# A change to a kernel

A Trainium2 kernel in raw Bass. Each change is traced through the code before it is run; then its result is given, and at the end why.

## The inputs

From the reference program:

~~~python
kernel_name = 'mk_prb_d1_jaxref_r8_9901a1'
~~~

The reference program's inputs, by name, type and shape:

~~~text
L0_attn_x: float32 [2, 512, 256]
L0_attn_Wq: float32 [256, 256]
L0_attn_Wk: float32 [256, 64]
L0_attn_Wv: float32 [256, 64]
L0_attn_Wo: float32 [256, 256]
L0_ffn_SU_ug: float32 [256]
L0_ffn_SU_dp: float32 [1024]
L0_ffn_Wscale_ug: float32 [2048]
L0_ffn_Wscale_dp: float32 [256]
L0_ffn_W_up: float32 [1024, 256]
L0_ffn_W_gate: float32 [1024, 256]
L0_ffn_W_down: float32 [256, 1024]
~~~

## The kernel

This version passes the check below. Parts that the changes do not touch are left out, as marked.

~~~python
from contextlib import ExitStack
import concourse.bass as bass
from concourse import mybir
ALU = mybir.AluOpType
ACT = mybir.ActivationFunctionType
AX = mybir.AxisListType
F32 = mybir.dt.float32
F32R = mybir.dt.float32r
BF16 = mybir.dt.bfloat16
P = 128
B, S, E = 2, 512, 256
TOK = B * S
NH, NKV = 16, 4
D = E // NH
R = NH // NKV
F = 1024
KE = E // P
KF = F // P
C = S // P
T = TOK // P
NG = B * NKV
# ... lines 22 to 24 left out
Q_PART = (0, 0, 0, 1, 1, 2)
K_PART = (0, 1, 2, 0, 1, 0)
# ... lines 27 to 46 stand in the diff
            return c.enter_context(nc.sbuf_tensor(name, shape, dt))
        def sem(name):
            return ctx.enter_context(nc.semaphore(name))
        q_stack = sb("q_stack", [P, B * NH, S], BF16)
        k_stack = sb("k_stack", [P, NG, S], BF16)
        v_ones = sb("v_ones", [P, B, C, NKV, 32], F32)
        cst_sb = sb("cst_sb", [P, 3, P], F32)
        ident = cst_sb[:, 0, :]
# ... lines 55 to 62 left out
        s_up = sb("s_up", [P, KF], F32)
        s_dp = sb("s_dp", [P, KE], F32)
        half = sb("half", [P, C], F32)
        stats = sb("stats", [P, T, 6], F32)
        mv = sb("mv", [P, T, 2], F32)
        var_eps = sb("var_eps", [P, T], F32)
        rstd = sb("rstd", [P, T], F32)
        rowmax = sb("rowmax", [P, NG, C, R], F32)
# ... lines 71 to 77 stand in the diff
            xh = sb("xh", [P, KE, TOK // 2], F32R, c)
            xl = sb("xl", [P, KE, TOK // 2], F32R, c)
            xh1 = sb("xh1", [P, KE, TOK // 2], F32R, c)
            xl1 = sb("xl1", [P, KE, TOK // 2], F32R, c)
# ... lines 82 to 89 stand in the diff
            vT = sb("vT", [P, B, S], F32, c)
            wqkv_sb = sb("wqkv_sb", [P, KE, 3 * P], F32, c)
            wqkv_h = sb("wqkv_h", [P, KE, 3 * P], F32R, c)
# ... lines 93 to 95 left out
            wgu_l = sb("wgu_l", [P, KE, 2 * F], F32R, c)
            fh = sb("fh", [P, KE, TOK], F32R, c)
            fl = sb("fl", [P, KE, TOK], F32R, c)
            silu = sb("silu", [P, 2, S], F32, c)
# ... lines 100 to 112 stand in the diff
        ld_wgu = [sem(f"ld_wgu{i}") for i in range(GU_RING)]
        ld_wo, ld_xT = sem("ld_wo"), sem("ld_xT")
# ... lines 115 to 121 stand in the diff
        filled = sem("filled")
        stat_done = sem("stat_done")
# ... lines 124 to 126 left out
        xh_done, xl_done = sem("xh_done"), sem("xl_done")
        wqkv_hi, wqkv_lo = sem("wqkv_hi"), sem("wqkv_lo")
        wgu_hi, wgu_lo = sem("wgu_hi"), sem("wgu_lo")
        tile_done = sem("tile_done")
        tile_first = sem("tile_first")
        tile_rest = sem("tile_rest")
        part_m, part_l = sem("part_m"), sem("part_l")
        vT_done = sem("vT_done")
        v_turned = sem("v_turned")
        v_ready = sem("v_ready")
        s_done = sem("s_done")
        max_done = sem("max_done")
        negmax_done = sem("negmax_done")
        negmaxT_done = sem("negmaxT_done")
# ... lines 141 to 147 stand in the diff
        pv_done = sem("pv_done")
        oT_out = sem("oT_out")
        o_turned = sem("o_turned")
        recip_done, o_done = sem("recip_done"), sem("o_done")
        down_done = sem("down_done")
        acc_done = sem("acc_done")
        wo_hi, wo_lo = sem("wo_hi"), sem("wo_lo")
        ot_done = sem("ot_done")
        oh_done, ol_done = sem("oh_done"), sem("ol_done")
        attn_done = sem("attn_done")
        y_done = sem("y_done")
        block = ctx.enter_context(nc.Block())
        def toks(b):
            return slice(b * S, (b + 1) * S)
        @block.sync
        def _(sp):
# ... lines 164 to 171 stand in the diff
                    sp.wait_ge(wgu_hi, n - GU_RING + 1)
                    sp.wait_ge(wgu_lo, n - GU_RING + 1)
                sp.dma_start(wgu_sb[:, n % GU_RING, :, :],
# ... lines 175 to 181 stand in the diff
                sp.wait_ge(part_m, j + 1)
                sp.wait_ge(part_l, j + 1)
                rows = slice(0, 64 if what == "kv" else P)
                sp.dma_start(parts_dram[j, rows], part[rows, j, :, :]).then_inc(st_parts[j], 16)
            def load_stack(j):
                b, what = TILES[STACKED[j]]
# ... lines 188 to 211 left out
            for g in range(NG):
                sp.wait_ge(negmaxT_done, g + 1)
                for p in range(2):
                    sp.dma_start(q_stack[MAX_ROW + p:MAX_ROW + p + 1, g * R:(g + 1) * R, :],
                                 negmaxT[p * R:(p + 1) * R, g % 2, :]).then_inc(st_max[g], 16)
            sp.wait_ge(h_done, len(FFN))
            sp.dma_start(acc[:, :, :], xT.rearrange("(k p) n -> p k n", p=P)).then_inc(ld_xT, 16)
            sp.dma_start(wo_sb[:, :, :], wo.rearrange("(k p) n -> p k n", p=P)).then_inc(ld_wo, 16)
# ... lines 220 to 235 stand in the diff
                                   ALU.pow).then_inc(rstd_done, 1)
                if b == 0:
                    pool.wait_ge(wqkv_hi, 1)
                    pool.wait_ge(ld_wqkv, 16)
                    pool.tensor_tensor(wqkv_l[:, :, :], wqkv_sb[:, :, :], wqkv_h[:, :, :].bitcast(F32),
                                       ALU.subtract).then_inc(wqkv_lo, 1)
            def gate_up_lo(n):
# ... lines 243 to 245 left out
                pool.tensor_tensor(wgu_l[:, :, cols], wgu_sb[:, n % GU_RING, :, :],
                                   wgu_h[:, :, cols].bitcast(F32), ALU.subtract).then_inc(wgu_lo, 1)
            def hadamard_stage(s):
                src, dst = (wd_b, wd_a) if s % 2 else (wd_a, wd_b)
# ... lines 250 to 262 stand in the diff
            hadamard_stage(1)
# ... lines 264 to 269 stand in the diff
                u = probs[:, g % 2, k, :]
                if k < 2:
# ... lines 272 to 276 left out
                    v, pattern = u.rearrange("p (h q) -> p h q", h=4)[:, :, 0:P], [[0, 4], [1, P]]
                pool.affine_select(out=v, in_=v, pattern=pattern, compare_op=ALU.is_ge, fill=0.0, base=0,
# ... lines 279 to 284 stand in the diff
            act.copy(ident_bf[:, :], ident).then_inc(consts_cast, 1)
            act.copy(mask_bf[:, :], cst_sb[:, 2, :]).then_inc(consts_cast, 1)
            def gate_up_hi(n):
                act.wait_ge(ld_wgu[n % GU_RING], 16 * (n // GU_RING + 1))
                act.copy(wgu_h[:, :, n * 2 * P:(n + 1) * 2 * P],
# ... lines 290 to 300 stand in the diff
                j = STACKED.index(i)
                if what == "kv":
                    act.copy(vT[64:P, b, :], ps[64:P, :]).then_inc(vT_done, 1)
                    act.copy(part[0:64, j, 0, :], ps[0:64, :]).then_inc(tile_first, 1)
                else:
                    act.copy(part[:, j, 0, :], ps).then_inc(tile_first, 1)
            def mid_part(i):
                if TILES[i][1][0] == "f":
                    return
                j = STACKED.index(i)
# ... lines 311 to 353 stand in the diff
                for t in range(b * C, (b + 1) * C):
                    dve.wait_ge(ld_x[t // 2], 16)
                    ins = dve.bn_stats(stats[:, t, :], x_sb[:, t, :])
                ins.then_inc(stat_done, 1)
                dve.wait_ge(stat_done, 3 * b + 1)
                for t in range(b * C, (b + 1) * C):
                    ins = dve.bn_aggr(mv[:, t, :], stats[:, t, :])
                ins.then_inc(stat_done, 1)
                dve.wait_ge(stat_done, 3 * b + 2)
                dve.tensor_scalar(var_eps[:, b * C:(b + 1) * C], mv[:, b * C:(b + 1) * C, 1], EPS, None,
                                  ALU.add).then_inc(stat_done, 1)
            def normalise(b):
                dve.wait_ge(rstd_done, b + 1)
                for t in range(b * C, (b + 1) * C):
                    dve.tensor_scalar(x_sb[:, t, :], x_sb[:, t, :], mv[:, t, 0:1], rstd[:, t:t + 1],
# ... lines 369 to 380 stand in the diff
                                      ALU.subtract).then_inc(tile_rest, 1)
                    return
                j = STACKED.index(i)
                rows = slice(0, 64 if what == "kv" else P)
                if j >= 2:
                    dve.wait_ge(part_l, j - 1)
                dve.tensor_tensor(rest[rows, j % 2, :], ps[rows, :], part[rows, j, 0, :],
                                  ALU.subtract).then_inc(tile_rest, 1)
            def low_part(i):
                if TILES[i][1][0] == "f":
                    return
                j = STACKED.index(i)
                rows = slice(0, 64 if TILES[i][1] == "kv" else P)
                dve.wait_ge(part_m, j + 1)
                dve.tensor_tensor(part[rows, j, 2, :], rest[rows, j % 2, :], part[rows, j, 1, :],
                                  ALU.subtract).then_inc(part_l, 1)
            def v_out(b):
# ... lines 398 to 404 stand in the diff
            dve.wait_ge(ld_vec, 16)
            for k in range(KE):
                for m in range(KE):
                    dve.tensor_scalar(had[:, k, m * P:(m + 1) * P], cst_sb[:, 1, :], su_ug[:, k:k + 1],
                                      -1.0 if k and m else 1.0, ALU.mult, ALU.mult).then_inc(had_ready, 1)
# ... lines 410 to 412 left out
            x_lo(0, 1)
            normalise(1)
            dve.tensor_scalar(s_gate[:, :], s_gate_raw, 1.0 / 16, None, ALU.mult).then_inc(scales_ready, 1)
# ... lines 416 to 432 stand in the diff
                dve.wait_ge(s_done, i + 1)
                u = bank[:, 2 * (i % 2):2 * (i % 2) + 2, :]
# ... lines 435 to 452 left out
            def negated_max(g):
                dve.wait_ge(max_done, NS * (g + 1))
                dve.tensor_scalar(negmax[:, g, :, 0, :], rowmax[:, g, :, :], -1.0, None,
                                  ALU.mult).then_inc(negmax_done, 1)
                dve.wait_ge(negmax_done, 2 * g + 1)
# ... lines 458 to 471 stand in the diff
                    if k == 2 and 2 * g + AHEAD < len(FFN):
                        gated(2 * g + AHEAD)
                negated_max(g)
                if 2 * g + AHEAD + 1 < len(FFN):
# ... lines 476 to 590 stand in the diff
                    pe.wait_ge(wgu_lo, n + 1)
                    if u >= 2:
# ... lines 593 to 606 stand in the diff
                    ins = pe.transpose(out.bitcast(BF16)[0:2 * R, c * P:(c + 1) * P],
                                       negmax[:, g, c, :, :].rearrange("p a r -> p (a r)"), ident_bf[:, :])
                return ins
            def scores(g, k):
                b, kv = divmod(g, NKV)
                i = g * NS + k
                c, heads = S_UNITS[k]
                n = P * (c + 1)
                if i >= 2:
                    pe.wait_ge(max_done, i - 1)
                if k == 0:
                    pe.wait_ge(ld_stack[3 * b], 16 * TERMS)
                    pe.wait_ge(ld_stack[3 * b + 1 + kv // 2], 16 * TERMS)
                if k == MT_UNIT and g:
                    turn_max(g - 1, bank[:, 2 * (i % 2) + 1, :])
                u = bank[:, 2 * (i % 2):2 * (i % 2) + 2, :].rearrange("p u n -> p (u n)")
                for a, r in enumerate(heads):
                    at = a * (n if c < 2 else S)
                    pe.matmul(u[:, at:at + n], q_stack[0:MAX_ROW, g * R + r, c * P:(c + 1) * P],
                              k_stack[0:MAX_ROW, g, 0:n], start=True, stop=False)
# ... lines 627 to 659 stand in the diff
                    blocks = [(2 * (k - 2) + a, j, a * S + at) for a in range(2) for j, at in ((3, 0), (1, P))]
                else:
                    blocks = [(a, 2, a * 2 * P) for a in range(R)]
                for r, j, at in blocks:
                    ins = pe.matmul(u[:, at:at + S - j * P], k_stack[0:STACK, g, j * P:(j + 1) * P],
                                    q_stack[0:STACK, g * R + r, j * P:S], start=True, stop=True)
                ins.then_inc(t_done, 1)
# ... lines 667 to 740 stand in the diff
    import concourse.bacc as bacc
# ... lines 742 to 748 left out
    hadamard = np.array([[1.0]], np.float32)
    while hadamard.shape[0] < P:
        hadamard = np.block([[hadamard, hadamard], [hadamard, -hadamard]])
# ... lines 752 to 765 left out
    ins = [nc.dram_tensor(f"in_{name}", a.shape, mybir.dt.from_np(a.dtype), kind="ExternalInput").ap()
           for name, a in arrays.items()]
# ... lines 768 to 772 left out
~~~

## The check

Each version is built for the chip and then run in the instruction-level simulator with its race detector on. The run must end, and the outputs must be finite and agree with the reference within bounds. A version can fail by a data race, a semaphore race, a deadlock, NaN or inf, wrong values, a read of memory that it has not written, or a refusal by the build. The simulator fills memory that was never written with NaN and refuses most reads of bytes that still belong to an earlier tile.

## Change 1, to the kernel above

~~~diff
--- before.py
+++ after.py
@@ -27,20 +27,36 @@
 TERMS = len(Q_PART)
 MAX_ROW = TERMS * D
 STACK = MAX_ROW + 2
+PV_ORDER = (0, 1, 3, 2)
 TILES = [(b, what) for b in range(B) for what in ("kv", "q0", "q1", "f0", "f1")]
+TILE_BANK = (4, 5, 6, 7, 1, 0, 1, 2, 3, 0)
 STACKED = [i for i, (b, what) in enumerate(TILES) if what[0] != "f"]
-TRANSFORMED = [i for i, (b, what) in enumerate(TILES) if what[0] == "f"]
+TURN_BANK = ((0, 1), (2, 3))
+V_BANK = (0, 1)
+HAD_BANK = (2, 3, 6, 7)
+OPENING = [("T", 0), ("H", 0), (0,), (1,), ("T", 1), (2,), ("V", 0), (3,), (4,), ("F", 0), (5,), (6,),
+           ("F", 1), (7,), (8,), ("F", 2), (9,), ("V", 1), ("F", 3)]
+AHEAD = sum(step[0] == "F" for step in OPENING)
 S_UNITS = [(3, (0, 1)), (3, (2, 3)), (0, (0, 1, 2, 3)), (1, (0, 1, 2, 3)), (2, (0, 1)), (2, (2, 3))]
 NS = len(S_UNITS)
 MT_UNIT = 2
 NT = 5
 FFN = [(b, n) for b in range(B) for n in range(KF)]
-AHEAD = 2
+EARLY = 2
+H_RING = 4
+SLOTS = (NG - EARLY) * NT
+PAUSE = 3 * KF
 GU_RING = 4
-def psum_tile(i):
-    return 4 + i % 4
 def ffn_bank(u):
-    return 6 - 2 * (u % 2)
+    return 4 + 2 * (u % 2)
+def t_bank(i):
+    return 4 + 2 * (i % 2)
+def split_after(slot):
+    if slot % 3 == 0 and 0 < slot < PAUSE:
+        return slot // 3 + H_RING - 1
+    return {PAUSE + 1: KF + H_RING - 1, PAUSE + 4: KF + H_RING}.get(slot)
+def last_split():
+    return max(split_after(s) or 0 for s in range(SLOTS))
 def block_kernel(nc, x, xT, wqkv, wgu, wd, wo, vec, cst, yT, parts_dram):
     with ExitStack() as ctx:
         def sb(name, shape, dt, c=ctx):
@@ -71,7 +87,6 @@
         negmax = sb("negmax", [P, NG, C, 2, R], BF16)
         negmaxT = sb("negmaxT", [2 * R, 2, S], BF16)
         recip = sb("recip", [P, C, R], F32)
-        wd_a = sb("wd_a", [P, KF, E], F32)
         wd_b = sb("wd_b", [P, KF, E], F32)
         h_sb = [sb("h_b0", [P, KF, S], F32), None]
         with ExitStack() as c:
@@ -82,8 +97,11 @@
         xh, xl = [xh, xh1], [xl, xl1]
         h_sb[1] = sb("h_b1", [P, KF, S], F32)
         with ExitStack() as c:
+            wd_a = sb("wd_a", [P, KF, E], F32, c)
+        w2_h = sb("w2_h", [P, KF, E], F32R)
+        with ExitStack() as c:
             x_sb = sb("x_sb", [P, T, E], F32, c)
-        w2 = sb("w2", [P, KF, E], F32)
+        w2_l = sb("w2_l", [P, KF, E], F32R)
         with ExitStack() as c:
             part = sb("part", [P, len(STACKED), 3, S], BF16, c)
             rest = sb("rest", [P, 2, S], F32, c)
@@ -100,13 +118,16 @@
         probs = sb("probs", [P, 2, NT, 2 * S], F32)
         acc = sb("acc", [P, KE, TOK], F32)
         o_sb = sb("o_sb", [P, T, E], F32)
-        oT_sb = sb("oT_sb", [P, 2, S], F32)
+        with ExitStack() as c:
+            oT_sb = sb("oT_sb", [P, 2, S], F32, c)
+        out_sb = sb("out_sb", [P, 2, S], F32)
+        h_hi = sb("h_hi", [P, H_RING, S], F32R)
+        h_lo = sb("h_lo", [P, H_RING, S], F32R)
         oh = sb("oh", [P, KE, TOK], F32R)
         ol = sb("ol", [P, KE, TOK], F32R)
         wo_sb = sb("wo_sb", [P, KE, E], F32)
         wo_h = sb("wo_h", [P, KE, E], F32R)
         wo_l = sb("wo_l", [P, KE, E], F32R)
-        out_sb = sb("out_sb", [P, B * KE, S], F32)
         bank = ctx.enter_context(nc.psum_tensor("bank", [P, 8, S], F32))
         ld_x = [sem(f"ld_x{i}") for i in range(4)]
         ld_cst, ld_vec, ld_wqkv, ld_wd = sem("ld_cst"), sem("ld_vec"), sem("ld_wqkv"), sem("ld_wd")
@@ -115,7 +136,7 @@
         st_parts = [sem(f"st_parts{j}") for j in range(len(STACKED))]
         ld_stack = [sem(f"ld_stack{j}") for j in range(len(STACKED))]
         st_max = [sem(f"st_max{g}") for g in range(NG)]
-        st_y = sem("st_y")
+        st_y = [sem(f"st_y{i}") for i in range(B * KE)]
         consts_cast = sem("consts_cast")
         scales_ready = sem("scales_ready")
         had_ready = sem("had_ready")
@@ -141,7 +162,10 @@
         gate_done, up_done = sem("gate_done"), sem("up_done")
         silu_done, h_done = sem("silu_done"), sem("h_done")
         stage_done = sem("stage_done")
-        w2_made, w2_ready = sem("w2_made"), sem("w2_ready")
+        had_made, had_out = sem("had_made"), sem("had_out")
+        w2_hi, w2_lo = sem("w2_hi"), sem("w2_lo")
+        h_hi_done, h_lo_done = sem("h_hi_done"), sem("h_lo_done")
+        h_used = sem("h_used")
         t_done = sem("t_done")
         exp_done = sem("exp_done")
         probs_masked = sem("probs_masked")
@@ -164,8 +188,9 @@
             x_t = x.rearrange("(t p) e -> p t e", p=P)
             for i in range(4):
                 sp.dma_start(x_sb[:, 2 * i:2 * i + 2, :], x_t[:, 2 * i:2 * i + 2, :]).then_inc(ld_x[i], 16)
+            sp.dma_start(wqkv_sb[:, :, :], wqkv.rearrange("(k p) n -> p k n", p=P)).then_inc(ld_wqkv, 16)
+            sp.dma_start(wd_b[:, :, :], wd.rearrange("(k p) n -> p k n", p=P)).then_inc(ld_wd, 16)
             sp.dma_start(vec_sb[:, :], vec).then_inc(ld_vec, 16)
-            sp.dma_start(wqkv_sb[:, :, :], wqkv.rearrange("(k p) n -> p k n", p=P)).then_inc(ld_wqkv, 16)
             wgu_t = wgu.rearrange("(k p) n -> p k n", p=P)
             def load_gate_up(n):
                 if n >= GU_RING:
@@ -175,7 +200,6 @@
                              wgu_t[:, :, n * 2 * P:(n + 1) * 2 * P]).then_inc(ld_wgu[n % GU_RING], 16)
             for n in range(GU_RING):
                 load_gate_up(n)
-            sp.dma_start(wd_a[:, :, :], wd.rearrange("(k p) n -> p k n", p=P)).then_inc(ld_wd, 16)
             def store_stack(j):
                 b, what = TILES[STACKED[j]]
                 sp.wait_ge(tile_first, STACKED[j] + 1)
@@ -220,16 +244,15 @@
             for i in range(B * KE):
                 sp.wait_ge(y_done, i + 1)
                 b, m = divmod(i, KE)
-                sp.dma_start(yT[m * P:(m + 1) * P, toks(b)], out_sb[:, i, :]).then_inc(st_y, 16)
-            sp.wait_ge(st_y, 16 * B * KE)
+                sp.dma_start(yT[m * P:(m + 1) * P, toks(b)], out_sb[:, i % 2, :]).then_inc(st_y[i], 16)
+            for i in range(B * KE):
+                sp.wait_ge(st_y[i], 16)
         @block.gpsimd
         def _(pool):
-            pool.dma_start(cst_sb[:, :, :], cst.rearrange("(c p) n -> p c n", p=P)).then_inc(ld_cst, 16)
             pool.memset(half[:, :], -0.5).then_inc(filled, 1)
+            pool.wait_ge(filled, 1)
             pool.memset(v_ones[:, :, :, :, :], 1.0).then_inc(filled, 1)
             pool.wait_ge(filled, 2)
-            pool.memset(k_stack[MAX_ROW:MAX_ROW + 2, :, :], 1.0).then_inc(filled, 1)
-            pool.wait_ge(filled, 3)
             for b in range(B):
                 pool.wait_ge(stat_done, 3 * (b + 1))
                 pool.tensor_tensor(rstd[:, b * C:(b + 1) * C], var_eps[:, b * C:(b + 1) * C], half[:, :],
@@ -250,13 +273,14 @@
                 if s:
                     pool.wait_ge(stage_done, 2 * s)
                 else:
-                    pool.wait_ge(ld_wd, 16)
+                    pool.wait_ge(had_out, 4)
                 a = src[:, :, :].rearrange("p (u two w) n -> p two u (w n)", two=2, w=1 << s)
                 o = dst[:, :, :].rearrange("p (u two w) n -> p two u (w n)", two=2, w=1 << s)
                 pool.tensor_tensor(o[:, 0], a[:, 0], a[:, 1], ALU.add).then_inc(stage_done, 1)
                 pool.tensor_tensor(o[:, 1], a[:, 0], a[:, 1], ALU.subtract).then_inc(stage_done, 1)
             for n in range(4):
                 gate_up_lo(n)
+            pool.memset(k_stack[MAX_ROW:MAX_ROW + 2, :, :], 1.0).then_inc(filled, 1)
             hadamard_stage(0)
             gate_up_lo(4)
             gate_up_lo(5)
@@ -264,6 +288,9 @@
             gate_up_lo(6)
             gate_up_lo(7)
             hadamard_stage(2)
+            pool.wait_ge(w2_hi, 1)
+            pool.tensor_tensor(w2_l[:, :, :], wd_b[:, :, :], w2_h[:, :, :].bitcast(F32),
+                               ALU.subtract).then_inc(w2_lo, 1)
             for i in range(NG * NT):
                 g, k = divmod(i, NT)
                 pool.wait_ge(exp_done, i + 1)
@@ -279,6 +306,7 @@
                                    channel_multiplier=-1).then_inc(probs_masked, 1)
         @block.scalar
         def _(act):
+            act.dma_start(cst_sb[:, :, :], cst.rearrange("(c p) n -> p c n", p=P)).then_inc(ld_cst, 16)
             act.wait_ge(ld_wqkv, 16)
             act.copy(wqkv_h[:, :, :], wqkv_sb[:, :, :]).then_inc(wqkv_hi, 1)
             act.wait_ge(ld_cst, 16)
@@ -290,11 +318,11 @@
                          wgu_sb[:, n % GU_RING, :, :]).then_inc(wgu_hi, 1)
             def x_hi(b, k):
                 act.wait_ge(xT_done, KE * b + k + 1)
-                act.copy(xh[b][:, k, :], bank[:, KE * b + k, :]).then_inc(xh_done, 1)
+                act.copy(xh[b][:, k, :], bank[:, TURN_BANK[b][k], :]).then_inc(xh_done, 1)
             def tile_hi(i):
                 b, what = TILES[i]
                 act.wait_ge(tile_done, i + 1)
-                ps = bank[:, psum_tile(i), :]
+                ps = bank[:, TILE_BANK[i], :]
                 if what[0] == "f":
                     act.copy(fh[:, int(what[1]), toks(b)], ps).then_inc(tile_first, 1)
                     return
@@ -311,43 +339,71 @@
                 rows = slice(0, 64 if TILES[i][1] == "kv" else P)
                 act.wait_ge(tile_rest, i + 1)
                 act.copy(part[rows, j, 1, :], rest[rows, j % 2, :]).then_inc(part_m, 1)
-            x_hi(0, 0)
-            x_hi(0, 1)
-            gate_up_hi(0)
-            x_hi(1, 0)
-            x_hi(1, 1)
-            for i in range(len(TILES)):
-                tile_hi(i)
-                if i:
-                    mid_part(i - 1)
-                if i in (3, 4, 8):
-                    gate_up_hi({3: 1, 4: 2, 8: 3}[i])
-            mid_part(len(TILES) - 1)
-            act.wait_ge(scales_ready, 3)
-            for u, (b, n) in enumerate(FFN):
-                if 4 + u < KF:
-                    gate_up_hi(4 + u)
+            def gate(u):
+                b, n = FFN[u]
+                act.wait_ge(scales_ready, 3)
                 act.wait_ge(gate_done, u + 1)
                 if u >= 2:
                     act.wait_ge(h_done, u - 1)
                 act.activation(silu[:, u % 2, :], bank[:, ffn_bank(u), :], ACT.Silu,
                                scale=s_gate[:, n:n + 1]).then_inc(silu_done, 1)
+            last = None
+            for kind, *at in OPENING:
+                if kind == "T":
+                    x_hi(at[0], 0)
+                    x_hi(at[0], 1)
+                    gate_up_hi(at[0])
+                elif kind == "H":
+                    for q in range(4):
+                        act.wait_ge(had_made, q + 1)
+                        act.copy(wd_a[:, 2 * q:2 * q + 2, :],
+                                 bank[:, HAD_BANK[q], :].rearrange("p (k n) -> p k n", k=2)).then_inc(had_out, 1)
+                elif kind == "F":
+                    gate(at[0])
+                elif kind != "V":
+                    tile_hi(kind)
+                    if last is not None:
+                        mid_part(last)
+                    last = kind
+                    if kind in (4, 6):
+                        gate_up_hi({4: 2, 6: 3}[kind])
+            for u in range(AHEAD, len(FFN)):
+                if u < KF:
+                    gate_up_hi(u)
+                gate(u)
+                if u == len(FFN) - 4:
+                    act.wait_ge(stage_done, 6)
+                    act.copy(w2_h[:, :, :], wd_b[:, :, :]).then_inc(w2_hi, 1)
             def exps(i):
                 g, k = divmod(i, NT)
                 act.wait_ge(t_done, i + 1)
                 if g >= 2:
-                    act.wait_ge(pv_done, g - 1)
-                act.activation(probs[:, g % 2, k, :], bank[:, 2 * (i % 2):2 * (i % 2) + 2, :], ACT.Exp,
+                    act.wait_ge(pv_done, C * (g - 2) + (1, 1, 3, 3, 4)[k])
+                act.activation(probs[:, g % 2, k, :], bank[:, t_bank(i):t_bank(i) + 2, :], ACT.Exp,
                                scale=SCALE).then_inc(exp_done, 1)
+            def split_h(i):
+                b, n = divmod(i, KF)
+                if i >= H_RING:
+                    act.wait_ge(h_used, i - H_RING + 1)
+                else:
+                    act.wait_ge(h_done, len(FFN))
+                act.copy(h_hi[:, i % H_RING, :], h_sb[b][:, n, :]).then_inc(h_hi_done, 1)
             for i in range(NG * NT):
                 exps(i)
-                if i == 4:
+                slot = i - EARLY * NT
+                if i in (1, 3, 5, 7):
+                    split_h(i // 2)
+                if i == 8:
                     act.wait_ge(ld_wo, 16)
                     act.copy(wo_h[:, :, :], wo_sb[:, :, :]).then_inc(wo_hi, 1)
+                if slot >= 0 and split_after(slot) is not None:
+                    split_h(split_after(slot))
+            for i in range(last_split() + 1, B * KF):
+                split_h(i)
             for i in range(B * KE):
                 b, k = divmod(i, KE)
                 act.wait_ge(ot_done, i + 1)
-                act.copy(oh[:, k, toks(b)], bank[:, k, :]).then_inc(oh_done, 1)
+                act.copy(oh[:, k, toks(b)], bank[:, 4 + i, :]).then_inc(oh_done, 1)
         @block.vector
         def _(dve):
             def statistics(b):
@@ -369,12 +425,12 @@
                                       ALU.subtract, ALU.mult).then_inc(norm_done, 1)
             def x_lo(b, k):
                 dve.wait_ge(xh_done, KE * b + k + 1)
-                dve.tensor_tensor(xl[b][:, k, :], bank[:, KE * b + k, :], xh[b][:, k, :].bitcast(F32),
+                dve.tensor_tensor(xl[b][:, k, :], bank[:, TURN_BANK[b][k], :], xh[b][:, k, :].bitcast(F32),
                                   ALU.subtract).then_inc(xl_done, 1)
             def tile_lo(i):
                 b, what = TILES[i]
                 dve.wait_ge(tile_first, i + 1)
-                ps = bank[:, psum_tile(i), :]
+                ps = bank[:, TILE_BANK[i], :]
                 if what[0] == "f":
                     m = int(what[1])
                     dve.tensor_tensor(fl[:, m, toks(b)], ps, fh[:, m, toks(b)].bitcast(F32),
@@ -398,7 +454,7 @@
                 dve.wait_ge(v_turned, b + 1)
                 dve.wait_ge(filled, 2)
                 dve.tensor_copy(v_ones[:, b, :, :, 0:D],
-                                bank[:, 2 * b, 0:E].rearrange("p (c g d) -> p c g d", c=C, g=NKV)
+                                bank[:, V_BANK[b], 0:E].rearrange("p (c g d) -> p c g d", c=C, g=NKV)
                                 ).then_inc(v_ready, 1)
             statistics(0)
             dve.wait_ge(ld_cst, 16)
@@ -416,17 +472,26 @@
             dve.scalar_tensor_tensor(s_up[:, :], s_up_raw, 1.0 / 16, su_dp, ALU.mult,
                                      ALU.mult).then_inc(scales_ready, 1)
             dve.tensor_scalar(s_dp[:, :], s_dp_raw, 1.0 / 32, None, ALU.mult).then_inc(scales_ready, 1)
-            x_lo(1, 0)
-            x_lo(1, 1)
-            for i in range(len(TILES)):
-                tile_lo(i)
-                if i:
-                    low_part(i - 1)
-                if i == 3:
-                    v_out(0)
-                if i == 8:
-                    v_out(1)
-            dve.wait_ge(scales_ready, 3)
+            def gated(u):
+                b, n = FFN[u]
+                dve.wait_ge(up_done, u + 1)
+                dve.wait_ge(silu_done, u + 1)
+                dve.scalar_tensor_tensor(h_sb[b][:, n, :], bank[:, ffn_bank(u) + 1, :], s_up[:, n:n + 1],
+                                         silu[:, u % 2, :], ALU.mult, ALU.mult).then_inc(h_done, 1)
+            last = None
+            for kind, *at in OPENING[2:]:
+                if kind == "T":
+                    x_lo(1, 0)
+                    x_lo(1, 1)
+                elif kind == "V":
+                    v_out(at[0])
+                elif kind == "F":
+                    gated(at[0])
+                elif kind != "H":
+                    tile_lo(kind)
+                    if last is not None:
+                        low_part(last)
+                    last = kind
             def unit_max(g, k):
                 i = g * NS + k
                 c, heads = S_UNITS[k]
@@ -458,14 +523,6 @@
                 dve.scalar_tensor_tensor(negmax[:, g, :, 1, :], rowmax[:, g, :, :], -1.0,
                                          negmax[:, g, :, 0, :], ALU.mult, ALU.subtract
                                          ).then_inc(negmax_done, 1)
-            def gated(u):
-                b, n = FFN[u]
-                dve.wait_ge(up_done, u + 1)
-                dve.wait_ge(silu_done, u + 1)
-                dve.scalar_tensor_tensor(h_sb[b][:, n, :], bank[:, ffn_bank(u) + 1, :], s_up[:, n:n + 1],
-                                         silu[:, u % 2, :], ALU.mult, ALU.mult).then_inc(h_done, 1)
-            for u in range(AHEAD):
-                gated(u)
             for g in range(NG):
                 for k in range(NS):
                     unit_max(g, k)
@@ -476,115 +533,135 @@
                     gated(2 * g + AHEAD + 1)
             dve.wait_ge(s_done, NG * NS + 1)
             turned_max(NG - 1, bank[:, 1, :])
-            for q in range(4):
-                dve.wait_ge(w2_made, q + 1)
-                dve.tensor_copy(w2[:, 2 * q:2 * q + 2, :],
-                                bank[:, 4 + q, :].rearrange("p (k n) -> p k n", k=2)).then_inc(w2_ready, 1)
             def oT(g):
-                dve.wait_ge(pv_done, g + 1)
-                dve.tensor_copy(oT_sb[:, g % 2, :], bank[:, 4 + g % 2, :]).then_inc(oT_out, 1)
+                dve.wait_ge(pv_done, C * (g + 1))
+                dve.tensor_copy(oT_sb[:, g % 2, :], bank[:, 0, :]).then_inc(oT_out, 1)
             def normalised(g):
                 b, kv = divmod(g, NKV)
                 dve.wait_ge(o_turned, g + 1)
-                v = bank[:, 6, :].rearrange("p (c r w) -> p c r w", c=C, r=R)
+                v = bank[:, 1, :].rearrange("p (c r w) -> p c r w", c=C, r=R)
                 dve.reciprocal(recip[:, :, :], v[:, :, :, D]).then_inc(recip_done, 1)
                 dve.wait_ge(recip_done, g + 1)
                 o = o_sb[:, b * C:(b + 1) * C, kv * R * D:(kv + 1) * R * D]
                 dve.tensor_tensor(o.rearrange("p c (r d) -> p c r d", r=R), v[:, :, :, 0:D],
                                   recip[:, :, :].unsqueeze(3).to_broadcast([P, C, R, D]),
                                   ALU.mult).then_inc(o_done, 1)
-            def add_ffn(d):
-                b, m = divmod(d, KE)
-                dve.wait_ge(down_done, d + 1)
+            def split_h(i):
+                b, n = divmod(i, KF)
+                dve.wait_ge(h_hi_done, i + 1)
+                dve.tensor_tensor(h_lo[:, i % H_RING, :], h_sb[b][:, n, :],
+                                  h_hi[:, i % H_RING, :].bitcast(F32), ALU.subtract).then_inc(h_lo_done, 1)
+            def add_ffn(b):
+                dve.wait_ge(down_done, b + 1)
                 dve.wait_ge(ld_xT, 16)
-                dve.scalar_tensor_tensor(acc[:, m, toks(b)], bank[:, 7, :], s_dp[:, m:m + 1],
-                                         acc[:, m, toks(b)], ALU.mult, ALU.add).then_inc(acc_done, 1)
+                for m in range(KE):
+                    dve.scalar_tensor_tensor(acc[:, m, toks(b)], bank[:, 2 + m, :], s_dp[:, m:m + 1],
+                                             acc[:, m, toks(b)], ALU.mult, ALU.add).then_inc(acc_done, 1)
+            def turned_lo(i):
+                b, k = divmod(i, KE)
+                dve.wait_ge(oh_done, i + 1)
+                dve.tensor_tensor(ol[:, k, toks(b)], bank[:, 4 + i, :], oh[:, k, toks(b)].bitcast(F32),
+                                  ALU.subtract).then_inc(ol_done, 1)
+            def result(i):
+                b, m = divmod(i, KE)
+                dve.wait_ge(attn_done, i + 1)
+                dve.wait_ge(acc_done, i + 1)
+                if i >= 2:
+                    dve.wait_ge(st_y[i - 2], 16)
+                dve.tensor_tensor(out_sb[:, i % 2, :], bank[:, 4 + i, :], acc[:, m, toks(b)],
+                                  ALU.add).then_inc(y_done, 1)
+            for i in range(H_RING):
+                split_h(i)
             dve.wait_ge(wo_hi, 1)
             dve.tensor_tensor(wo_l[:, :, :], wo_sb[:, :, :], wo_h[:, :, :].bitcast(F32),
                               ALU.subtract).then_inc(wo_lo, 1)
-            for p in range(1, NG):
-                if p >= 2:
-                    normalised(p - 2)
-                if p in (2, 5):
-                    add_ffn(p // 3)
-                oT(p - 1)
-            add_ffn(2)
+            for slot in range(SLOTS):
+                g, k = divmod(slot + EARLY * NT, NT)
+                if k == 1 and g >= 3:
+                    normalised(g - 3)
+                if split_after(slot) is not None:
+                    split_h(split_after(slot))
+                if slot == PAUSE:
+                    add_ffn(0)
+                if k == 4:
+                    oT(g - 2)
+            normalised(NG - 3)
+            oT(NG - 2)
+            split_h(last_split() + 1)
             normalised(NG - 2)
             oT(NG - 1)
+            split_h(last_split() + 2)
+            turned_lo(0)
+            turned_lo(1)
             normalised(NG - 1)
-            add_ffn(3)
-            for b in range(B):
-                for k in range(KE):
-                    dve.wait_ge(oh_done, KE * b + k + 1)
-                    dve.tensor_tensor(ol[:, k, toks(b)], bank[:, k, :], oh[:, k, toks(b)].bitcast(F32),
-                                      ALU.subtract).then_inc(ol_done, 1)
+            for i in range(last_split() + 3, B * KF):
+                split_h(i)
+            turned_lo(2)
+            turned_lo(3)
+            add_ffn(1)
             for i in range(B * KE):
-                b, m = divmod(i, KE)
-                dve.wait_ge(attn_done, i + 1)
-                dve.wait_ge(acc_done, i + 1)
-                dve.tensor_tensor(out_sb[:, i, :], bank[:, 2 + i % 2, :], acc[:, m, toks(b)],
-                                  ALU.add).then_inc(y_done, 1)
+                result(i)
         @block.tensor
         def _(pe):
-            def three_passes(out, wh, wl, vh, vl):
+            def three_passes(out, wh, wl, vh, vl, lo_there=None):
                 n = len(wh)
                 for k in range(n):
                     pe.matmul(out, wh[k], vh[k], start=k == 0, stop=False)
-                    pe.matmul(out, wh[k], vl[k], start=False, stop=False)
-                    ins = pe.matmul(out, wl[k], vh[k], start=False, stop=k == n - 1)
+                    pe.matmul(out, wl[k], vh[k], start=False, stop=False)
+                if lo_there:
+                    pe.wait_ge(*lo_there)
+                for k in range(n):
+                    ins = pe.matmul(out, wh[k], vl[k], start=False, stop=k == n - 1)
                 return ins
             def turn_x(b):
+                if b:
+                    pe.wait_ge(had_out, 2)
                 for k in range(KE):
                     for c in range(C):
                         t = b * C + c
                         if k == 0:
                             pe.wait_ge(norm_done, t + 1)
-                        ins = pe.transpose(bank[:, KE * b + k, c * P:(c + 1) * P],
+                        ins = pe.transpose(bank[:, TURN_BANK[b][k], c * P:(c + 1) * P],
                                            x_sb[:, t, k * P:(k + 1) * P], ident)
                     ins.then_inc(xT_done, 1)
             def projection(i):
                 b, what = TILES[i]
-                if i >= 4:
-                    pe.wait_ge(tile_first, i - 3)
-                    pe.wait_ge(tile_rest, i - 3)
-                    if TILES[i - 4][1] == "kv":
-                        pe.wait_ge(vT_done, TILES[i - 4][0] + 1)
+                if i in (2, 3):
+                    pe.wait_ge(had_out, i + 1)
+                elif i == 5:
+                    pe.wait_ge(v_ready, 1)
+                elif i == 6:
+                    pe.wait_ge(tile_rest, 5)
+                elif i == 7:
+                    pe.wait_ge(xl_done, 2 * KE)
+                elif i == 9:
+                    pe.wait_ge(vT_done, 2)
+                    pe.wait_ge(tile_rest, 6)
                 ks = range(KE)
+                pe.wait_ge(xh_done, KE * (b + 1))
                 if what[0] == "f":
+                    pe.wait_ge(had_ready, KE * KE)
+                    pe.wait_ge(xl_done, KE * (b + 1))
                     m = slice(int(what[1]) * P, (int(what[1]) + 1) * P)
-                    out = bank[:, psum_tile(i), :]
+                    out = bank[:, TILE_BANK[i], :]
                     for k in ks:
                         pe.matmul(out, had[:, k, m], xh[b][:, k, :], start=k == 0, stop=False)
                         ins = pe.matmul(out, had[:, k, m], xl[b][:, k, :], start=False, stop=k == KE - 1)
                 else:
+                    pe.wait_ge(wqkv_lo, 1)
                     m = {"q0": 0, "q1": 1, "kv": 2}[what]
                     m = slice(m * P, (m + 1) * P)
-                    ins = three_passes(bank[:, psum_tile(i), :], [wqkv_h[:, k, m] for k in ks],
+                    ins = three_passes(bank[:, TILE_BANK[i], :], [wqkv_h[:, k, m] for k in ks],
                                        [wqkv_l[:, k, m] for k in ks], [xh[b][:, k, :] for k in ks],
-                                       [xl[b][:, k, :] for k in ks])
+                                       [xl[b][:, k, :] for k in ks], (xl_done, KE * (b + 1)))
                 ins.then_inc(tile_done, 1)
             def turn_v(b):
                 pe.wait_ge(vT_done, b + 1)
+                pe.wait_ge(*((tile_rest, 7) if b else (xl_done, KE)))
                 for c in range(C):
-                    ins = pe.transpose(bank[:, 2 * b, c * 64:(c + 1) * 64],
+                    ins = pe.transpose(bank[:, V_BANK[b], c * 64:(c + 1) * 64],
                                        vT[64:P, b, c * P:(c + 1) * P], ident[64:P, 64:P])
                 ins.then_inc(v_turned, 1)
-            pe.wait_ge(ld_cst, 16)
-            turn_x(0)
-            pe.wait_ge(wqkv_lo, 1)
-            pe.wait_ge(xl_done, KE)
-            for i in range(0, 3):
-                projection(i)
-            turn_x(1)
-            turn_v(0)
-            pe.wait_ge(had_ready, KE * KE)
-            for i in range(3, 5):
-                projection(i)
-            pe.wait_ge(xl_done, 2 * KE)
-            for i in range(5, 10):
-                projection(i)
-                if i == 6:
-                    turn_v(1)
             def gate_or_up(u, which):
                 b, n = FFN[u]
                 if which == 0:
@@ -593,14 +670,22 @@
                         pe.wait_ge(silu_done, u - 1)
                 elif u >= 2:
                     pe.wait_ge(h_done, u - 1)
-                if u < 2:
-                    pe.wait_ge(tile_rest, 7 + 2 * u + which)
+                else:
+                    pe.wait_ge(tile_rest, 2 * u + which + 1)
+                    pe.wait_ge(vT_done, 1)
                 m = slice((2 * n + which) * P, (2 * n + which + 1) * P)
                 ks = range(KE)
                 ins = three_passes(bank[:, ffn_bank(u) + which, :], [wgu_h[:, k, m] for k in ks],
                                    [wgu_l[:, k, m] for k in ks], [fh[:, k, toks(b)] for k in ks],
                                    [fl[:, k, toks(b)] for k in ks])
                 ins.then_inc(up_done if which else gate_done, 1)
+            def hadamard():
+                pe.wait_ge(ld_wd, 16)
+                for q in range(4):
+                    for j in (2 * q, 2 * q + 1):
+                        ins = pe.matmul(bank[:, HAD_BANK[q], (j % 2) * E:(j % 2 + 1) * E], cst_sb[:, 1, :],
+                                        wd_b[:, j, :], start=True, stop=True)
+                    ins.then_inc(had_made, 1)
             def turn_max(g, out):
                 pe.wait_ge(negmax_done, 2 * (g + 1))
                 for c in range(C):
@@ -627,33 +712,16 @@
                     ins = pe.matmul(u[:, at + n - P:at + n], ident_bf[:, :], mask_bf[:, :],
                                     start=False, stop=True)
                 ins.then_inc(s_done, 1)
-            pe.wait_ge(consts_cast, 2)
-            for u in range(AHEAD):
-                gate_or_up(u, 0)
-                gate_or_up(u, 1)
-            pe.wait_ge(v_ready, 2)
-            for g in range(NG):
-                for k in range(NS):
-                    scores(g, k)
-                    u = 2 * g + AHEAD + k // 3
-                    if u < len(FFN) and k in (1, 2, 3, 5):
-                        gate_or_up(u, k in (2, 5))
-            pe.wait_ge(max_done, NG * NS)
-            turn_max(NG - 1, bank[:, 1, :]).then_inc(s_done, 1)
-            pe.wait_ge(stage_done, 6)
-            pe.wait_ge(h_done, len(FFN))
-            for q in range(4):
-                for j in (2 * q, 2 * q + 1):
-                    ins = pe.matmul(bank[:, 4 + q, (j % 2) * E:(j % 2 + 1) * E], cst_sb[:, 1, :],
-                                    wd_b[:, j, :], start=True, stop=True)
-                ins.then_inc(w2_made, 1)
             def transposed_scores(g, k):
                 i = g * NT + k
                 if i >= 2:
                     pe.wait_ge(exp_done, i - 1)
+                else:
+                    pe.wait_ge(h_done, len(FFN))
                 if k == 0:
                     pe.wait_ge(st_max[g], 32)
-                u = bank[:, 2 * (i % 2):2 * (i % 2) + 2, :].rearrange("p u n -> p (u n)")
+                    pe.wait_ge(filled, 3)
+                u = bank[:, t_bank(i):t_bank(i) + 2, :].rearrange("p u n -> p (u n)")
                 if k < 2:
                     blocks = [(2 * k + a, 0, a * S) for a in range(2)]
                 elif k < 4:
@@ -667,74 +735,123 @@
             def weighted_values(g, j):
                 b, kv = divmod(g, NKV)
                 pe.wait_ge(probs_masked, g * NT + {0: 2, 1: 4, 3: 4, 2: 5}[j])
-                if j == 0 and g >= 2:
-                    pe.wait_ge(oT_out, g - 1)
+                if j == 0 and g:
+                    pe.wait_ge(oT_out, g)
                 for r in range(R):
                     unit, at = {0: (r // 2, r % 2 * S), 1: (2 + r // 2, r % 2 * S + P),
                                 3: (2 + r // 2, r % 2 * S), 2: (4, r * 2 * P)}[j]
-                    ins = pe.matmul(bank[32 * r:32 * (r + 1), 4 + g % 2, j * P:S], v_ones[:, b, j, kv, :],
+                    ins = pe.matmul(bank[32 * r:32 * (r + 1), 0, j * P:S], v_ones[:, b, j, kv, :],
                                     probs[:, g % 2, unit, at:at + S - j * P], start=j == 0, stop=j == 2,
                                     skip_group_check=True)
-                if j == 2:
-                    ins.then_inc(pv_done, 1)
+                ins.then_inc(pv_done, 1)
             def turn_o(g):
                 pe.wait_ge(oT_out, g + 1)
                 if g:
                     pe.wait_ge(o_done, g)
                 for c in range(C):
-                    ins = pe.transpose(bank[:, 6, c * P:(c + 1) * P], oT_sb[:, g % 2, c * P:(c + 1) * P], ident)
+                    ins = pe.transpose(bank[:, 1, c * P:(c + 1) * P], oT_sb[:, g % 2, c * P:(c + 1) * P], ident)
                 ins.then_inc(o_turned, 1)
             def down():
-                for d in range(B * KE):
-                    b, m = divmod(d, KE)
+                for b in range(B):
+                    if b:
+                        pe.wait_ge(acc_done, KE * b)
                     for n in range(KF):
-                        if n == 0 and d:
-                            pe.wait_ge(acc_done, d)
-                        ins = pe.matmul(bank[:, 7, :], w2[:, n, m * P:(m + 1) * P], h_sb[b][:, n, :],
-                                        start=n == 0, stop=n == KF - 1)
-                        if n == KF - 1:
-                            ins.then_inc(down_done, 1)
-                        yield
+                        i = b * KF + n
+                        pe.wait_ge(h_hi_done, i + 1)
+                        pe.wait_ge(h_lo_done, i + 1)
+                        hi, lo = h_hi[:, i % H_RING, :], h_lo[:, i % H_RING, :]
+                        for m in range(KE):
+                            out, ms = bank[:, 2 + m, :], slice(m * P, (m + 1) * P)
+                            pe.matmul(out, w2_h[:, n, ms], hi, start=n == 0, stop=False)
+                            yield
+                            pe.matmul(out, w2_l[:, n, ms], hi, start=False, stop=False)
+                            yield
+                            ins = pe.matmul(out, w2_h[:, n, ms], lo, start=False, stop=n == KF - 1)
+                            if m == KE - 1:
+                                ins.then_inc(h_used, 1)
+                            yield
+                    pe.sem_inc(down_done, 1)
+            def turn_attention(b):
+                pe.wait_ge(o_done, NKV * (b + 1))
+                for k in range(KE):
+                    for c in range(C):
+                        ins = pe.transpose(bank[:, 4 + KE * b + k, c * P:(c + 1) * P],
+                                           o_sb[:, b * C + c, k * P:(k + 1) * P], ident)
+                    ins.then_inc(ot_done, 1)
+            def project_out(b):
+                pe.wait_ge(ol_done, KE * (b + 1))
+                pe.wait_ge(wo_lo, 1)
+                ks = range(KE)
+                for m in range(KE):
+                    ms = slice(m * P, (m + 1) * P)
+                    three_passes(bank[:, 4 + KE * b + m, :], [wo_h[:, k, ms] for k in ks],
+                                 [wo_l[:, k, ms] for k in ks], [oh[:, k, toks(b)] for k in ks],
+                                 [ol[:, k, toks(b)] for k in ks]).then_inc(attn_done, 1)
+            pe.wait_ge(ld_cst, 16)
+            for kind, *at in OPENING:
+                if kind == "T":
+                    turn_x(at[0])
+                elif kind == "H":
+                    hadamard()
+                elif kind == "V":
+                    turn_v(at[0])
+                elif kind == "F":
+                    gate_or_up(at[0], 0)
+                    gate_or_up(at[0], 1)
+                else:
+                    projection(kind)
+            pe.wait_ge(consts_cast, 2)
+            pe.wait_ge(v_ready, 2)
+            pe.wait_ge(tile_rest, len(TILES))
+            for g in range(NG):
+                for k in range(NS):
+                    scores(g, k)
+                    u = 2 * g + AHEAD + k // 3
+                    if u < len(FFN):
+                        if k in (1, 2, 3, 5):
+                            gate_or_up(u, k in (2, 5))
+                    elif k < NT:
+                        transposed_scores(g - (NG - EARLY), k)
+            pe.wait_ge(max_done, NG * NS)
+            turn_max(NG - 1, bank[:, 1, :]).then_inc(s_done, 1)
             steps = down()
-            pe.wait_ge(w2_ready, 4)
-            PV_ORDER = (0, 1, 3, 2)
-            for g in range(NG):
-                for k in range(NT):
-                    transposed_scores(g, k)
-                    if g and k < 4:
-                        weighted_values(g - 1, PV_ORDER[k])
-                    if g >= 2 and k == 1:
-                        turn_o(g - 2)
-                    if k in (0, 2, 4):
-                        next(steps)
+            pe.wait_ge(negmaxT_done, NG)
+            pe.wait_ge(w2_lo, 1)
+            for slot in range(SLOTS):
+                g, k = divmod(slot + EARLY * NT, NT)
+                if k == 0:
+                    weighted_values(g - 2, 0)
+                    if g >= 3:
+                        turn_o(g - 3)
+                if k == 2:
+                    weighted_values(g - 2, 3)
+                transposed_scores(g, k)
+                if k == 1:
+                    weighted_values(g - 2, 1)
+                if k == 3:
+                    weighted_values(g - 2, 2)
+                if slot != PAUSE:
+                    next(steps)
+                    next(steps)
+            turn_o(NG - 3)
+            for j in PV_ORDER:
+                weighted_values(NG - 2, j)
+            next(steps)
+            next(steps)
+            turn_attention(0)
             turn_o(NG - 2)
-            next(steps)
             for j in PV_ORDER:
                 weighted_values(NG - 1, j)
+            for _ in range(6):
+                next(steps)
             turn_o(NG - 1)
+            for _ in range(6):
+                next(steps)
+            turn_attention(1)
+            project_out(0)
             for _ in steps:
                 pass
-            pe.wait_ge(exp_done, NG * NT)
-            pe.wait_ge(wo_lo, 1)
-            for b in range(B):
-                pe.wait_ge(o_done, NKV * (b + 1))
-                if b:
-                    pe.wait_ge(ol_done, KE)
-                for k in range(KE):
-                    for c in range(C):
-                        ins = pe.transpose(bank[:, k, c * P:(c + 1) * P],
-                                           o_sb[:, b * C + c, k * P:(k + 1) * P], ident)
-                    ins.then_inc(ot_done, 1)
-            for b in range(B):
-                pe.wait_ge(ol_done, KE * (b + 1))
-                for m in range(KE):
-                    if b:
-                        pe.wait_ge(y_done, m + 1)
-                    ks = range(KE)
-                    ms = slice(m * P, (m + 1) * P)
-                    three_passes(bank[:, 2 + m, :], [wo_h[:, k, ms] for k in ks], [wo_l[:, k, ms] for k in ks],
-                                 [oh[:, k, toks(b)] for k in ks],
-                                 [ol[:, k, toks(b)] for k in ks]).then_inc(attn_done, 1)
+            project_out(1)
 def kernel(L0_attn_x, L0_attn_Wq, L0_attn_Wk, L0_attn_Wv, L0_attn_Wo, L0_ffn_SU_ug, L0_ffn_SU_dp,
            L0_ffn_Wscale_ug, L0_ffn_Wscale_dp, L0_ffn_W_up, L0_ffn_W_gate, L0_ffn_W_down):
     import numpy as np
~~~

### Trace

1. Hunks in order.
 - Constants: `TILE_BANK`, `TURN_BANK`, `V_BANK`, `HAD_BANK`, `OPENING`, `AHEAD` = 4, `EARLY` = 2, `SLOTS` = 30, `PAUSE` = 24, `ffn_bank`, `t_bank`, `split_after`.
 - SBUF: `wd_a`, `x_sb` and `oT_sb` sit in closed stacks followed by `w2_h`, `w2_l` and `out_sb`. `h_hi` and `h_lo` are new rings, and `out_sb` shrinks to two slots.
 - Semaphores: `st_y` per store; new `had_made`, `had_out`, `w2_hi`, `w2_lo`, `h_hi_done`, `h_lo_done`, `h_used`.
 - SP: load order and stores. Pool: the ones memset moves, `hadamard_stage(0)` waits `had_out`, and `w2_l` is made.
 - Scalar and vector: the opening follows `OPENING`; h is split; exps, oT and results are reordered.
 - Tensor: `three_passes`, the waits of `projection` and `gate_or_up`, `hadamard`, `down`, the slots and the tail.

2. Reused space: does `w2_h` overwrite a live `wd_a`? `[P, KF, E]` F32 is 8 KiB in both. Stage 2 reads `wd_a` and writes `wd_b`; its two increments bring `stage_done` to 6, and `act.wait_ge(stage_done, 6)` precedes the copy. `w2_l` over `x_sb` is written after `w2_hi`, which follows gates that depend on `turn_x(1)`. `out_sb` over `oT_sb` is written after `attn_done`, and PE issues every `turn_o` before `project_out`; the Trainium skill states that matmuls complete in program order. These close.

3. Hadamard path: `hadamard()` writes banks 2, 3, 6 and 7, and ACT drains them with `had_out` 1 to 4. `turn_x(1)` writes banks 2 and 3 after `had_out` 2. `projection(2)` (bank 6) waits 3, and `projection(3)` (bank 7) waits 4. Pool writes `wd_b` only after `had_out` 4, so PE has finished reading it. Closed.

4. Opening projections. Tile 4 uses bank 1, whose transposed x was last read by `x_lo(0, 1)`; `turn_v(0)` earlier on PE waits `xl_done` KE = 2. Tile 5 uses bank 0 after `v_ready` 1. Tile 6 (bank 1) waits `tile_rest` 5, and tile 7 (bank 2) waits `xl_done` 4. Tile 9 (bank 0) waits `vT_done` 2 and `tile_rest` 6. These close.

5. First gate: `OPENING` runs `(3,), (4,), ("F", 0)`. The condition is now `if which == 0:` with `pe.wait_ge(wgu_lo, n + 1)` and `if u >= 2:`, then `elif u >= 2:`, then `else:`. The removed line was a separate `if u < 2:` with `tile_rest, 7 + 2 * u + which`, which applied to both values of `which`. The `else:` belongs to the chain, so it runs only for `which == 1` and `u < 2`. For u = 0, which = 0 the only wait left is `wgu_lo` ≥ 1.

6. Question: does anything else order `gate_or_up(0, 0)` after its inputs? It reads `fh[:, 0..1, toks(0)]` and `fl[:, 0..1, toks(0)]`. These are written by `tile_hi(3)`, `tile_hi(4)` on ACT and `tile_lo(3)`, `tile_lo(4)` on DVE, signalled as `tile_first` 4, 5 and `tile_rest` 4, 5. Tile 4's writers start only after `tile_done` 5, which PE raises with the last matmul of `projection(4)`, immediately before the gate.
 - PE's earlier waits are `had_out`, `xh_done`, `xl_done`, `wqkv_lo`, `had_ready` and `vT_done` 1. None follows tile 3 or 4.
 - `wgu_lo` 1 comes from Pool after ACT's `gate_up_hi(0)`, issued at step `("T", 0)`, before any tile. Part of `gate_up_lo` is left out, but its producer on ACT precedes the tiles.
 - The first wait on `tile_rest` 5 is in `projection(6)`, two steps later.
 So PE may read `fh` and `fl` of tile 4 while ACT and DVE write them or before. Even the `which == 1` branch asks only for `tile_rest` 2.

7. The same gate writes bank 4, which holds tile 0. `tile_lo(0)` on DVE reads `bank[:, TILE_BANK[0], :]` = bank 4, signalled by `tile_rest` 1; the gate does not wait for it. The Trainium skill says a TensorE write and a VectorE read on one bank and quadrant at once is a collision. For u = 1, gate: bank 6 holds tile 2, but PE has by then passed `tile_rest` 5, so that one closes.

8. Attention-phase banks: early transposed scores use banks 4 to 7 and, for i < 2, wait `h_done` 16. Units up to u = 15 are issued by g = 5, and `transposed_scores(0, 0)` is issued at g = 6, so that wait is met. `exps` for g ≥ 2 wait 4(g − 2) + (1, 1, 3, 3, 4): blocks 0, 1, 3 and 2 in order, and unit k = 0 is read by j = 0 alone. Closed.

9. `down()` and the pause. Per n there are KE × 3 = 6 yields, so b = 0 gives 48. Slots 0 to 23 make 2 × 24 = 48 calls, leaving the generator at its last yield, before `pe.sem_inc(down_done, 1)`. Slot 24 calls nothing. Slot 25 maps to index 35, (g, k) = (7, 0), and first issues `weighted_values(5, 0)`, which waits `oT_out` ≥ 5. On DVE, slot 24 runs `add_ffn(0)` (waits `down_done` 1) before `oT(4)`, the fifth `oT_out`. PE therefore waits for `oT(4)` and DVE waits for an increment behind PE's wait: a cycle, on any schedule. In addition, `sem_inc` is attached to no matmul; the Trainium skill warns that an increment on a sequencer instruction does not signal completion.

10. Tail: `result(i)` reuses `out_sb` slot i % 2 after `st_y[i - 2]`, each semaphore having one store. `turn_attention(0)` uses banks 4 and 5 after the last transposed scores; `o_done` 4 lies ahead of it, and its bank was read by exps whose probabilities PE has only partly waited for. This lies beyond the hang and is left there.

11. Weighing: two faults stand. The hang at slot 25 is certain but lies late in the run. The unordered accesses at the first gate come in the opening: `fh`/`fl` of tile 4 against PE's read, and bank 4 against `tile_lo(0)`. No printed wait orders them, so the race detector should meet them long before slot 25. Reading unwritten `fh` could appear as a read of memory that it has not written instead, but the missing order is the same. The forecast is a data race first, with a deadlock as the second candidate.

Verdict before the run: it fails with a data race (chance of passing: 4 in 100).

### Result

The version failed with a data race.

~~~text
PsumBankConflict: PSUM bank conflict (core 0): PE WRITE(bank) and the earlier Activation READ(bank) both use PSUM bank 4, partitions 0-31, and nothing orders them: the earlier instruction is Activation instruction #13 and engine PE is only synchronized with Activation instructions through #12.
Prior Instruction I-333 : ACT TensorCopy out=[dt.bfloat16@part_set:[[9216, 64], [1, 512]]] in=[dt.float32@bank_set+2048:[[4096, 64], [1, 512]]]  update:S[tile_first]++1
Current Instruction I-1106 :  PE Matmult wait:S[wgu_lo]>=1 out=[dt.float32@bank_set+2048:[[4096, 128], [1, 512]]] in=[dt.float32r@fh_set:[[2048, 128], [1, 512]], dt.float32r@wgu_h_set:[[4096, 128], [1, 128]]] start_tensor_calc=True stop_tensor_calc=False tile_size=(128, 128) tile_position=(0, 0) 
~~~

## Trying a fix

Steps 5 to 7 found the missing wait: the PE write waits only `wgu_lo` ≥ 1, while Activation instruction #13, the `tile_first` copy of tile 0, may still be reading bank 4. The patch gives both halves `tile_rest` 5 and `vT_done` 1; it also cures step 9's `down_done` cycle through `h_used`.

~~~diff
--- before.py
+++ after.py
@@ -553,5 +553,5 @@
                                   h_hi[:, i % H_RING, :].bitcast(F32), ALU.subtract).then_inc(h_lo_done, 1)
             def add_ffn(b):
-                dve.wait_ge(down_done, b + 1)
+                dve.wait_ge(h_used, KF * (b + 1))
                 dve.wait_ge(ld_xT, 16)
                 for m in range(KE):
@@ -671,6 +671,6 @@
                 elif u >= 2:
                     pe.wait_ge(h_done, u - 1)
-                else:
-                    pe.wait_ge(tile_rest, 2 * u + which + 1)
+                if u < 2:
+                    pe.wait_ge(tile_rest, 5)
                     pe.wait_ge(vT_done, 1)
                 m = slice((2 * n + which) * P, (2 * n + which + 1) * P)
@@ -771,5 +771,4 @@
                                 ins.then_inc(h_used, 1)
                             yield
-                    pe.sem_inc(down_done, 1)
             def turn_attention(b):
                 pe.wait_ge(o_done, NKV * (b + 1))
~~~

`tile_rest` 5 follows `tile_first` 5, so tile 0's bank and tile 4's `fh` and `fl` are settled before either half; projection 4 is already issued, so no cycle arises. `h_used` reaches 8 on the matmul of call 48, before slot 24, and 16 at the end. The tail rests on transitive order: `oT_out` 6 covers the exps of unit 38 through `h_hi_done` 13. Left-out lines keep some risk; a pass is likely. Chance of passing: 83 in 100.

The patched version failed with a data race.

~~~text
RaceCondition: Serialization hazard (Pool instruction with Q7 core 6 writing SBUF partitions 96-111 then Pool instruction with Q7 core 0 writing SBUF partitions 96-111): the earlier instruction is Pool instruction #14 and engine Pool is only synchronized with Pool instructions through #11 when the current instruction issues; two Q7 cores both reading, or both writing, the same 16 SBUF partitions at the same time can corrupt data and hang the Pool engine (seen on trn2 hardware). Make the Pool engine wait for the earlier instruction's completion before it issues the current one.
Earlier instruction:
I-204 :  PL TensorTensor wait:S[ld_wgu3]>=16 out=[dt.float32r@wgu_l_set+768:[[4096, 128], [2048, 2], [1, 256]]] in=[dt.float32@wgu_sb_set+1536:[[2048, 128], [1, 512]], dt.float32@wgu_h_set+768:[[4096, 128], [2048, 2], [1, 256]]] op=AluOpType.subtract  update:S[wgu_lo]++1
Current instruction:
[cut]
~~~

### A second try, on top of the first

The first fault is gone; another that it hid now shows. The message names Pool instruction #14, the subtract with `ld_wgu3` that increments `wgu_lo`, so `gate_up_lo(3)`. Pool is synchronized only through #11. The current instruction's text is cut, but Q7 core 0 writing partitions 96-111 fits the moved memset of `k_stack[MAX_ROW:MAX_ROW + 2, :, :]`: MAX_ROW is 6 × 16 = 96, and cores are counted from the operand's start partition, while core 6 serves partition 96 of a full-height operand. The change dropped the neighbouring wait on `filled` 3 and put the memset behind four subtracts. A repair needs completion on both sides: `wgu_lo` 4 before it, and `filled` 3 before `hadamard_stage(0)`, where the same slip recurs in reverse. The memset keeps its new place.

~~~diff
--- before.py
+++ after.py
@@ -281,5 +281,7 @@
             for n in range(4):
                 gate_up_lo(n)
+            pool.wait_ge(wgu_lo, 4)
             pool.memset(k_stack[MAX_ROW:MAX_ROW + 2, :, :], 1.0).then_inc(filled, 1)
+            pool.wait_ge(filled, 3)
             hadamard_stage(0)
             gate_up_lo(4)
~~~

`wgu_lo` reaches 4 only when `gate_up_lo(3)` completes, and `filled` reaches 3 only with this memset, so core 0 and core 6 are apart on both sides. Both waits are on Pool's own earlier instructions, so they add no cycle. The other printed Pool operands start at partition 0. What remains is a fault later in the run, which this stop hid; the tail traces clean in the printed code. Chance of passing: 84 in 100.

The patched version passed the check.

The run confirms that the last patch removes the reported hazard; the patched version was not run on a chip. It cures the fault: the `k_stack` memset starts after `gate_up_lo(3)` has completed, and `hadamard_stage(0)` starts after the memset has completed. No run tested `filled` 3 or the `h_used` wait alone. The first try's "a pass is likely" was wrong. Its `vT_done` 1 adds no order, since `turn_v(0)` has already waited for it.

## Why change 1 failed

A PSUM bank and quadrant must be ordered between engines, by the message's own rule. The earlier kernel's `tile_rest` 7 protected this gate. On a chip a read that collides in a bank can return wrong data, and the gate could read `fh`/`fl` before tile 4's parts are written.

The Pool rule is separate: program order does not keep two Q7 cores off the same 16 partitions. The earlier kernel had waits on `filled` on both sides of the memset.

The trace in hindsight. Step 5 decided it: the `else:` leaves the gate half with `wgu_lo` alone. Step 7 reached bank 4 and tile 0 but named only `tile_lo(0)` on DVE; the reported reader is `tile_hi(0)` on ACT.

Step 6 is false in "PE's earlier waits are `had_out`, `xh_done`, `xl_done`…": `ld_cst`, `norm_done` and `ld_wd` also precede; its finding stands.

Step 1 lists "the ones memset moves", but no step checks that move, so the Pool fault was missed, and step 11's "two faults stand" is too few: it leaves out that fault and step 9's `sem_inc`.

Step 9's deadlock recounts correctly, but no run showed it: the first try had already replaced the `down_done` wait.

Step 10's open doubt closes in print: `oT_out` 6 follows DVE's `split_h(12)`, which follows ACT's `exps(38)`.

To carry over. When a wait guarding two halves of a unit is folded into an `if`/`elif`/`else` chain, list which wait each half still has on its first trips, and check it against every engine that last used the reused PSUM bank and every engine that writes the inputs of that half.
